# A change to a kernel

A Trainium2 kernel in raw Bass. Each change is traced through the code before it is run; then its result is given, and at the end why.

## The inputs

From the reference program:

~~~python
kernel_name = 'mk_macaron_d1_jaxref_r8_d94de5'
~~~

The reference program's inputs, by name, type and shape:

~~~text
L0_attn_x: float32 [4, 512, 128]
L0_attn_W_attn: float32 [384, 128]
L0_attn_b_attn: float32 [384]
L0_attn_W_proj: float32 [128, 128]
L0_attn_b_proj: float32 [128]
L0_ffn_wqkv: float32 [2, 128, 1536]
L0_ffn_q_scale: float32 [2, 64]
L0_ffn_k_scale: float32 [2, 64]
L0_ffn_wo: float32 [2, 512, 128]
L0_ffn_ln_g: float32 [2, 128]
L0_ffn_ln_b: float32 [2, 128]
L0_ffn_w1: float32 [2, 128, 682]
L0_ffn_b1: float32 [2, 682]
L0_ffn_w2: float32 [2, 341, 128]
L0_ffn_b2: float32 [2, 128]
~~~

## The kernel

This version passes the check below. Parts that the changes do not touch are left out, as marked.

~~~python
import math
import concourse.bass as bass
from concourse import mybir
from contextlib import ExitStack
import numpy as np
BATCH, SEQ, DIM = 4, 512, 128
HEADS, DH, WIN = 8, 64, 64
INNER = HEADS * DH
LAYERS = 2
HID = int(DIM * 4 * 2 / 3)
TILES = SEQ // 128
HB = [114, 114, HID - 228]
HO = [0, 114, 228]
NH, HD = 16, DIM // 16
BIG = -1e30
ARENA = 27216
C_ID, C_CEN, C_ONE, C_F = 0, 128, 256, 384
C_KEPT = C_F + 2 * SEQ
C_MF, C_MS, C_CS, C_CT = (C_KEPT + 128 * i for i in range(4))
C_COS = C_KEPT + 512
C_SIN = C_COS + 2 * SEQ // 2
C_ALL = C_SIN + 2 * SEQ // 2
V_B1, V_B2, V_G, V_B, V_Q, V_V, V_P, V_O = 0, 12, 14, 16, 18, 20, 21, 22
def b1_column(l, a, m):
    return V_B1 + 4 * m + 2 * l + a
# ... lines 26 to 62 left out
def macaron(nc, x, W_attn, b_attn, W_proj, b_proj, wqkv, q_scale, k_scale, wo, ln_g, ln_b,
            w1, b1, w2, b2, cst, out):
    F, BF = mybir.dt.float32, mybir.dt.bfloat16
    FR = mybir.dt.float32r
    ALU, ACT, AX = mybir.AluOpType, mybir.ActivationFunctionType, mybir.AxisListType.X
    ctx = ExitStack()
    with ctx:
        def sb(name, shape, dt=F):
            return ctx.enter_context(nc.sbuf_tensor(name, shape, dt))
        def sem(name):
            return ctx.enter_context(nc.semaphore(name))
        PS = ctx.enter_context(nc.psum_tensor("PS", [128, 8, 512], F))
# ... lines 75 to 79 left out
        C = sb("C", [128, C_KEPT])
# ... lines 81 to 104 left out
        at = [0]
        def carve(*shape):
            n = int(np.prod(shape))
            v = arena[:, at[0]:at[0] + n]
            at[0] += n
            if len(shape) == 2:
                v = v.rearrange("p (a b) -> p a b", a=shape[0])
            if len(shape) == 3:
                v = v.rearrange("p (a b c) -> p a b c", a=shape[0], b=shape[1])
            if len(shape) == 4:
                v = v.rearrange("p (a b c d) -> p a b c d", a=shape[0], b=shape[1], c=shape[2])
            return v
# ... lines 117 to 135 left out
        at[0] = 0
        V_SLOT = TILES * NH * (HD + 1) + 32
# ... lines 138 to 147 left out
        at[0] = beyond
        stacks_0 = carve(2 * NH * SEQ // 2 + V_SLOT)
        assert at[0] <= ARENA
        def stack(k, i):
            n = NH * SEQ // 2
            return (stacks_0, stacks_1)[k][:, i * n:(i + 1) * n]
        def v_slot(k):
            return (stacks_0, stacks_1)[k][:, NH * SEQ:]
        def v_heads(k):
            return v_slot(k)[:, 0:TILES * NH * (HD + 1)].rearrange("p (t h d) -> p t h d", t=TILES, h=NH)
# ... lines 158 to 167 left out
        CS = arena[:, beyond + 1024:beyond + 1024 + C_ALL - C_KEPT]
# ... lines 169 to 173 left out
        rows_zero = sem("rows_zero")
        vecs_ps = sem("vecs_ps")
        vecs_done = sem("vecs_done")
        masks_done = sem("masks_done")
        xt_ps = sem("xt_ps")
        scaled = sem("scaled")
        tables_done = sem("tables_done")
        folded = sem("folded")
        w_ps = sem("w_ps")
        w_done = sem("w_done")
        bias_ps = sem("bias_ps")
        eps_set = sem("eps_set")
        zeroed = sem("zeroed")
        hi_done = sem("hi_done")
        h_ready = sem("h_ready")
        w_hi = sem("w_hi")
        w_split = sem("w_split")
        w_again = sem("w_again")
        qk_done = sem("qk_done")
        qkv_done = sem("qkv_done")
        sq_done = sem("sq_done")
        v_ready = sem("v_ready")
# ... lines 196 to 201 left out
        rotc_done = sem("rotc_done")
        qr_done = sem("qr_done")
        kr_done = sem("kr_done")
        qktr_done = sem("qktr_done")
# ... lines 206 to 213 left out
        rden_done = sem("rden_done")
        pn_done = sem("pn_done")
        pttr_done = sem("pttr_done")
        pta_done = sem("pta_done")
# ... lines 218 to 269 left out
        def y_count(L, b):
            return (L + L // 2) * 4 + b + 1
        def y_after(L, b):
            return (L + 1 + L // 2) * 4 + b + 1
        def tile(L, b, j, back):
            while j < back:
                if isinstance(b, int) and b == 0:
                    if L % 2 == 0:
                        return None
                    L, b = L - 1, BATCH
                b, back = b - 1, back - 4
            return L, b, j - back
        def stages(L, b, j, live):
            return [(L, b, j) if live else None] + [tile(L, b, j, k) if live or j < k else None
                                                   for k in range(1, 5)]
        def windows(t, ahead):
            L, b, j = t
            return 8 * L + 2 * b + (j + ahead) // 2 + 1
        def late(t, n):
            return not isinstance(t[1], int) or num(t) >= n
        def num(t):
            L, b, j = t
            return 16 * L + 4 * b + j
        def norm_index(L, b):
            if L == 1 and isinstance(b, int) and b == BATCH - 1:
                return 12
            return (4 + 4 * L + b) if L < 2 else (SECOND_NORM + 4 + 4 * (L - 2) + b)
        def mid_norm(n):
            return 12 + n if n else 11
        SECOND_NORM = 16
        CENTRE_BANK, VARIANCE_BANK = (3, 4, 5, 6), (0, 1, 2, 7)
        PAIRS, LAG = 8 * BATCH, 4
        STACKED = 16 * (2 * 3 * 3 + 1)
# ... lines 303 to 322 left out
        ROUNDS = PAIRS + LAG
        ROUND = [("scores", 0), ("transposed", 0), ("scores", 1), ("slot", 0), ("scores", 2),
                 ("transposed", 1), ("scores", 3), ("slot", 1), ("transposed", 2), ("scores", 4), ("slot", 2)]
        TAIL = [("pv", 4 * BATCH - 1), ("o", 4 * BATCH - 1), ("y", BATCH - 1), ("project", BATCH - 1)]
        USES = [w for r in range(ROUNDS) for w in slots(r) if w is not None] + TAIL
        def bank_of(what, n):
            early = {"centre": 0, "variance": 1, "q": 0, "k": 1, "v": 2}
            return PS[:, early[what] if n == 0 and what in early else 7, :]
        def freed(what, n):
            return {"centre": (m_hc, n + 1), "variance": (lnr_done, mid_norm(n) + 1),
                    "q": (m_f, 2 * n + 1), "k": (m_f, 2 * n + 2), "v": (m_vp, n + 1),
                    "max": (m_m2, n + 1), "pv": (m_osb, n + 1), "o": (m_yt, n + 1),
                    "y": (m_ya, n + 1), "project": (x_ready, 4 + n + 1)}[what]
        def s_units(n):
            h = 2 * (n % 8)
            return [[(0, h, 3)], [(0, h, 2), (384, h, 0)], [(0, h + 1, 3)],
                    [(0, h + 1, 2), (384, h + 1, 0)], [(0, h, 1), (256, h + 1, 1)]]
        def st_units(n):
            h = 2 * (n % 8)
            return [[(0, 0, h, 0), (1, 0, h, 1), (1, 384, h, 3)],
                    [(2, 0, h + 1, 0), (3, 0, h + 1, 1), (3, 384, h + 1, 3)],
                    [(4, 0, h, 2), (4, 256, h + 1, 2)]]
# ... lines 345 to 376 left out
        def _(sp):
# ... lines 378 to 385 left out
            def stack_max(n):
                b, g = n // 4, n % 4
                sp.wait_ge(m_m4, n + 1)
                for i in range(3):
                    sp.dma_start(qstb[b % 2][72 + i:73 + i, 4 * g:4 * g + 4, :],
                                 mpartb[0:16, i, :]).then_inc(max_stacked[g], 16)
            def stack_parts(b):
                k = b % 2
                sp.wait_ge(zeroed, 2 + min(b, 1))
                if b >= 2:
                    sp.wait_ge(m_st, 24 * (b - 1))
# ... lines 397 to 404 left out
            def window_values(n):
                j = n % 4
                sp.wait_ge(v_ready, n + 1)
                if n >= 2:
                    sp.wait_ge(pv_done, n - 1)
                sp.dma_start(vm[0:64, j % 2, :], v_s[0:64, j, :]).then_inc(vm_done[j % 2], 16)
                sp.dma_start(vm[64:128, j % 2, :], v_s[64:128, (j + 3) % 4, :]).then_inc(vm_done[j % 2], 16)
            sp.wait_ge(zeroed, 1)
            for n in range(8 * BATCH):
                window_values(n)
# ... lines 415 to 421 left out
            for l in range(LAYERS):
                sp.dma_start(wq_in[:, l, :], wqkv[l]).then_inc(w_again, 16)
            sp.wait_ge(zeroed, 4)
            for n in range(8 * BATCH, 16 * BATCH):
                window_values(n)
# ... lines 427 to 433 left out
        def _(pe):
            mm, tr = nc.tensor.matmul, nc.tensor.transpose
            def q_product(t):
                (L, b, j), n = t, num(t)
                pe.wait_ge(h_ready, n + 1)
                if isinstance(b, int) and n in (0, 16, 32):
                    pe.wait_ge(w_split, n // 16 + 1)
                if isinstance(b, int) and n == 0:
                    pe.wait_ge(vecs_done, 1)
                if not (isinstance(b, int) and n == 0):
                    pe.wait_ge(qn_done, n)
                    pe.wait_ge(v_ready, n)
                split_product(qk_ps[:, 0:512], L, j, 0)
            def split_product(out, L, j, c):
                hi, lo = (h_in[:, j % 2, i, :].bitcast(FR) for i in range(2))
                w_hi, w_lo = (w[:, L % 2, 512 * c:512 * c + 512].bitcast(FR) for w in (wqkv_s, wq_low))
                mm(out, hi, w_hi, start=True, stop=False)
                mm(out, hi, w_lo, start=False, stop=False)
                return mm(out, lo, w_hi, start=False, stop=True)
            def kv_products(t):
                L, b, j = t
                split_product(qk_ps[:, 512:1024], L, j, 1).then_inc(qk_done, 1)
                split_product(v_ps, L, j, 2).then_inc(qkv_done, 1)
            def qk_transposes(t):
                (L, b, j), n = t, num(t)
                pe.wait_ge(qr_done, n + 1)
                pe.wait_ge(kr_done, n + 1)
                if isinstance(b, int) and n in (0, 32):
                    pe.wait_ge(hn_done, L // 2 * SECOND_NORM + 4)
                if not (isinstance(b, int) and n < 2):
                    pe.wait_ge(pta_done, n - 1)
                    pe.wait_ge(ptd_done, n - 1)
                for i in range(8):
                    last = tr(tr_ps[:, i * 128:(i + 1) * 128], qr[:, i * 128:(i + 1) * 128], ident)
                last.then_inc(qktr_done, 1)
# ... lines 469 to 491 left out
            def p_transposes(t, newer, behind):
                n = num(t)
                pe.wait_ge(pn_done, n + 1)
                if newer is not None:
                    m = num(newer)
# ... lines 497 to 519 left out
            def project(t):
                L, n = t[0], num(t)
                pe.wait_ge(oev_done, n + 1)
                for k in range(4):
                    last = mm(o_ps[:, 0:128], wo_s[:, L % 2, k, :], oT[:, k, :], start=k == 0, stop=k == 3)
                last.then_inc(wo_done, 1)
            def mlp_centre(t):
                L, b, _ = t
                pe.wait_ge(z_done, num(t) + 1)
                mm(o_ps, centre, zT[:, b, 0:SEQ], start=True, stop=True).then_inc(cen_done, 1)
            def mlp_variance(t):
                q = norm_index(t[0], t[1])
                pe.wait_ge(csq_done, q + 1)
                mm(o_ps, mean, nsq[:, 0, :], start=True, stop=True).then_inc(var_done, 1)
# ... lines 534 to 560 left out
            def step(L, b, j, live=True):
                t0, t1, t2, t3, t4 = stages(L, b, j, live)
                mlp_due = t4 is not None and j == 3
                if t2 is not None:
                    scores(t2)
                if t4 is not None:
                    project(t4)
                if t3 is not None:
                    p_transposes(t3, t2, tile(L, b, j, 5) if j == 0 else None)
                if t0 is not None:
                    q_product(t0)
                if mlp_due:
                    mlp_centre(t4)
                if t0 is not None:
                    kv_products(t0)
                if mlp_due:
                    mlp_variance(t4)
                if t1 is not None:
                    qk_transposes(t1)
                if mlp_due:
                    pe.wait_ge(lnr_done, norm_index(t4[0], t4[1]) + 1)
                if t3 is not None:
                    pv(t3)
                if mlp_due:
                    mlp(t4, num(t0 if live else t4), live)
            def output(b):
                pe.wait_ge(x_ready, 12 + b + 1)
                for i in range(TILES):
                    last = tr(PS[:, b, i * 128:(i + 1) * 128], xT[:, b, i * 128:(i + 1) * 128], ident)
                last.then_inc(out_ps, 1)
            def bank7(what, n):
                i = USES.index((what, n))
                if i:
                    pe.wait_ge(*freed(*USES[i - 1]))
# ... lines 595 to 653 left out
            def st_unit(n, i):
                k = (n // 8) % 2
                if i == 0 and n % 2 == 0:
                    pe.wait_ge(max_stacked[n // 2 % 4], 48 * (n // 8 + 1))
                if n:
                    pe.wait_ge(m_exp, 3 * (n - 1) + i + 1)
                for bank, col, h, kt in st_units(n)[i]:
                    w = SEQ - 128 * kt
                    mm(PS[:, bank, col:col + w], kstb[k][0:96, h, 128 * kt:128 * kt + 128],
                       qstb[k][0:96, h, 128 * kt:SEQ], start=True, stop=False)
                    last = mm(PS[:, bank, col:col + 128], identb, mask_kq, start=False, stop=True)
                last.then_inc(m_st, 1)
            def drain(block_no, j):
                if j == 0:
                    pe.wait_ge(qn_done, 32 * (block_no + 1))
                    pe.wait_ge(v_ready, 32 * (block_no + 1))
                if block_no == 0:
                    for what in {0: ["centre"], 1: [], 2: ["variance"], 3: ["q", "k", "v"]}[j]:
                        slot(what, 0)
                    if j == 3:
                        pe.wait_ge(m_f, 2)
                        pe.wait_ge(m_vp, 1)
                else:
                    if j < 3:
                        output(j)
                    else:
                        pe.wait_ge(out_sb, 3)
            def layers(block_no):
                for L in (2 * block_no, 2 * block_no + 1):
                    for j in range(4):
                        base = block_no * SECOND_NORM
                        if L % 2 == 0 and j == 0:
                            pe.wait_ge(lnr_done, base + 3)
                        step(L, 0, j)
                        if L == 0 and j == 0:
                            weights()
                        if L == 0 and j == 1:
                            pe.wait_ge(folded, 1)
                            pe.wait_ge(masks_done, 1)
                            pe.wait_ge(rest_loaded, 16 * len(load_rest))
                    if L == 0:
                        pe.wait_ge(scaled, 2)
                    with pe.Fori(1, BATCH) as b:
                        for j in range(4):
                            step(L, b, j)
                for j in range(4):
                    drain(block_no, j)
                    step(L, BATCH, j, live=False)
            def norm_centre(b, wait_x):
                pe.wait_ge(x_ready, wait_x + b)
                mm(PS[:, CENTRE_BANK[b], :], centre, xT[:, b, :], start=True, stop=True).then_inc(cen_done, 1)
            def norm_mean(b, base):
                pe.wait_ge(csq_done, base + b + 1)
                mm(PS[:, VARIANCE_BANK[b], :], mean, nsq[:, b, :], start=True, stop=True).then_inc(var_done, 1)
            def small_vectors():
                pe.wait_ge(rows_loaded, 16 * len(load_rows))
                pe.wait_ge(lnr_done, 4)
                tr(PS[:, 2, 0:22], rows[:, :], ident[0:22, 0:22]).then_inc(vecs_ps, 1)
            def weights():
                pe.wait_ge(w1_loaded, 16 * len(load_w1))
                for i in range(4):
                    last = tr(PS[:, 7, i * 128:(i + 1) * 128], wa[:, i, :], ident)
                last.then_inc(w_ps, 1)
                pe.wait_ge(vecs_done, 1)
                pe.wait_ge(hn_done, 1)
# ... lines 719 to 763 left out
        def _(act):
            A = nc.scalar.activation
# ... lines 766 to 768 left out
            def scale_w1():
                act.wait_ge(bias_ps, 1)
                for l in range(LAYERS):
                    A(w1_s[:, l, :], w1_s[:, l, :], ACT.Copy, scale=vecs[:, V_G + l:V_G + l + 1]).then_inc(
                        scaled, 1)
            def squares(t):
                n = num(t)
                act.wait_ge(qk_done, n + 1)
                if not isinstance(t[1], int) or n:
                    act.wait_ge(ss_done, n)
                A(sq, qk_ps, ACT.Square).then_inc(sq_done, 1)
            def v_evict(t):
                n = num(t)
                act.wait_ge(qkv_done, n + 1)
                if not isinstance(t[1], int) or n >= 4:
                    act.wait_ge(pv_done, n - 3)
                    act.wait_ge(vm_done[(t[2] + 1) % 2], 32 * windows(t, -3))
                A(v_s[:, t[2], :], v_ps, ACT.Copy).then_inc(v_ready, 1)
            def norms_of_heads(t):
                n = num(t)
                act.wait_ge(ssc_done, n + 1)
                A(nrm[:, 2, :], nrm[:, 1, :], ACT.Ln, scale=65536.0).then_inc(lnq_done, 1)
                act.wait_ge(lnq_done, n + 1)
                if not isinstance(t[1], int) or n:
                    act.wait_ge(qn_done, n)
                A(rn, nrm[:, 2, :], ACT.Exp, scale=-0.5).then_inc(r_done, 1)
            def q_upper(t):
                n = num(t)
                act.wait_ge(qktr_done, n + 1)
                if isinstance(t[1], int) and n == 0:
                    act.wait_ge(zeroed, 1)
                else:
                    act.wait_ge(sc_done, n)
                A(qz[64:128, 1::2, :], tr_ps[64:128, 0:512].rearrange("p (h n) -> p h n", h=4),
                  ACT.Copy).then_inc(qzhi_done, 1)
            def k_evict(t):
                n = num(t)
                act.wait_ge(qktr_done, n + 1)
                if late(t, 1):
                    act.wait_ge(sc_done, n)
                A(kT[:, t[2] % 2, :, :], tr_ps[:, 512:1024].rearrange("p (h n) -> p h n", h=4),
                  ACT.Copy).then_inc(kt_done, 1)
            def softmax(t, heads):
                (L, b, j), n = t, num(t)
                k = j % 2
                act.wait_ge(max_done if heads[0] else maxlo_done, n + 1)
                if heads[0] == 0 and (not isinstance(b, int) or n >= 2):
                    act.wait_ge(pttr_done, n - 1)
                    act.wait_ge(rden_done, n - 1)
                for h in heads:
                    last = A(p_s[:, k, h, :], sc_ps[:, h * 128:(h + 1) * 128], ACT.Exp,
                             bias=nmax[:, k, h:h + 1], accum_out=den[:, k, h:h + 1])
                if heads[-1] == HEADS - 1:
                    last.then_inc(exp_done, 1)
            def pt_evict(t):
                n = num(t)
                act.wait_ge(pttr_done, n + 1)
                if not isinstance(t[1], int) or n:
                    act.wait_ge(pv_done, n)
                A(pT[:, 0:4, :], tr_ps[:, 0:512].rearrange("p (h n) -> p h n", h=4),
                  ACT.Copy).then_inc(pta_done, 1)
            def o_evict(t):
                n = num(t)
                act.wait_ge(pv_done, n + 1)
                if not isinstance(t[1], int) or n:
                    act.wait_ge(wo_done, n)
                A(oT, o_ps.rearrange("p (k n) -> p k n", k=4), ACT.Copy).then_inc(oev_done, 1)
            def log_deviation(q, src, k):
                act.wait_ge(var_done, q + 1)
                if not isinstance(q, int) or q:
                    act.wait_ge(hn_done, q - k)
                A(rstd[:, k, :], src, ACT.Ln, bias=cc[:, 0:1]).then_inc(lnr_done, 1)
            def inverse_deviation(q, k):
                act.wait_ge(lnr_done, q + 1)
                A(rstd[:, k, :], rstd[:, k, :], ACT.Exp, scale=-0.5).then_inc(rstd_done, 1)
            def block_deviations(base, batches):
                for b in batches:
                    log_deviation(base + b, PS[:, VARIANCE_BANK[b], :], b)
                    inverse_deviation(base + b, b)
            def norm_square(b, base):
                act.wait_ge(cen_done, base + b + 1)
                A(nsq[:, b, :], PS[:, CENTRE_BANK[b], :], ACT.Square).then_inc(csq_done, 1)
            def mlp_squares(t):
                q = norm_index(t[0], t[1])
                act.wait_ge(hc_done, 4 * t[0] + t[1] + 1)
                A(nsq[:, 0, :], hc[:, :], ACT.Square).then_inc(csq_done, 1)
            def mlp(t):
                L, b, _ = t
                nq = 4 * L + b
                for m in range(3):
                    act.wait_ge(g_done, 3 * nq + m + 1)
                    if not (isinstance(nq, int) and nq == 0):
                        act.wait_ge(w2_done, nq)
                    A(u_s[0:HB[m], m, :], PS[0:HB[m], (3, 4, 7)[m], :], ACT.Gelu,
                      bias=vecs[0:HB[m], b1_column(L % 2, 1, m):b1_column(L % 2, 1, m) + 1]).then_inc(gl_done, 1)
                nc.scalar.preload_act_table_set("natural_log_exp_and_others")
            def step(L, b, j, live=True):
                t0, t1, t2, t3, t4 = stages(L, b, j, live)
                mlp_due = t4 is not None and j == 3
                if t2 is not None:
                    softmax(t2, range(0, 4))
                    softmax(t2, range(4, 8))
                if t3 is not None:
                    pt_evict(t3)
                if mlp_due:
                    mlp_squares(t4)
                if t0 is not None:
                    squares(t0)
                if mlp_due:
                    q = norm_index(t4[0], t4[1])
                    log_deviation(q, o_ps, 0)
                    inverse_deviation(q, 0)
                if t1 is not None:
                    q_upper(t1)
                    k_evict(t1)
                if t3 is not None:
                    o_evict(t3)
                if t0 is not None:
                    norms_of_heads(t0)
                    v_evict(t0)
                if mlp_due:
                    mlp(t4)
            def slot(what, n):
# ... lines 892 to 902 left out
                if what == "v":
                    act.wait_ge(m_v, n + 1)
                    if n < 2:
                        act.wait_ge(zeroed, 2 + n)
                    if n >= 2:
                        act.wait_ge(m_pv, 4 * (n - 1))
# ... lines 909 to 921 left out
            def second_part(b):
                act.wait_ge(m_r1, b + 1)
                A(partb[:, 1, :, :], qkf, ACT.Copy).then_inc(m_p2, 1)
            def exp_unit(n, i):
                k = 2 * (n % 3)
                act.wait_ge(m_st, 3 * n + i + 1)
                if i == 0 and n >= 3:
                    act.wait_ge(m_pv, (n - 3) // 2 + 1)
                if i < 2:
                    A(pe_s[:, k + i, 0:1024], PS[:, 2 * i:2 * i + 2, :].rearrange("p a n -> p (a n)"),
                      ACT.Exp).then_inc(m_exp, 1)
                else:
                    A(pe_s[:, k:k + 2, 1024:1280], PS[:, 4, :].rearrange("p (a n) -> p a n", a=2),
                      ACT.Exp).then_inc(m_exp, 1)
            def drain(block_no, j):
                if block_no == 0:
                    for what in {0: [], 1: ["centre"], 2: [], 3: ["variance", "v", "k"]}[j]:
                        slot(what, 0)
                    if j == 3:
                        second_part(0)
                elif j:
                    output(j - 1)
            def output(b):
                act.wait_ge(out_ps, b + 1)
                A(otok[:, b, :], PS[:, b, :], ACT.Copy).then_inc(out_sb, 1)
            def layers(block_no):
                for L in (2 * block_no, 2 * block_no + 1):
                    for j in range(4):
                        step(L, 0, j)
                        if L == 0 and j == 1:
                            scale_w1()
                    with act.Fori(1, BATCH) as b:
                        for j in range(4):
                            step(L, b, j)
                for j in range(4):
                    drain(block_no, j)
                    step(L, BATCH, j, live=False)
            act.wait_ge(eps_set, 1)
# ... lines 960 to 984 left out
        def _(dve):
            V = nc.vector
            def low_part(t):
                (L, b, j), n = t, num(t)
                dve.wait_ge(hi_done, n + 1)
                V.tensor_tensor(h_in[:, j % 2, 1, :].bitcast(FR), yT[:, b, 128 * j:128 * j + 128],
                                h_in[:, j % 2, 0, :], ALU.subtract).then_inc(h_ready, 1)
            def sum_squares(t):
                n = num(t)
                dve.wait_ge(sq_done, n + 1)
                V.reduce_sum(nrm[:, 0, :], sq.rearrange("p (g d) -> p g d", d=DH), AX).then_inc(ss_done, 1)
                dve.wait_ge(ss_done, n + 1)
                if not isinstance(t[1], int) or n:
                    dve.wait_ge(lnq_done, n)
                V.tensor_scalar(nrm[:, 1, :], nrm[:, 0, :], 1e-24, None, ALU.max).then_inc(ssc_done, 1)
            def normalise(t):
                n, k = num(t), t[2] % 2
                dve.wait_ge(r_done, n + 1)
                if late(t, 1):
                    dve.wait_ge(rots_done, n)
                    dve.wait_ge(rotc_done, n)
                V.tensor_tensor(qn.rearrange("p (g d) -> p g d", d=DH),
                                qk_ps.rearrange("p (g d) -> p g d", d=DH),
                                rn.rearrange("p (g o) -> p g o", o=1).broadcast_to((128, 16, DH)),
                                ALU.mult).then_inc(qn_done, 1)
            def rotate(t):
# ... lines 1011 to 1013 left out
                if isinstance(b, int) and n in (0, 16):
                    dve.wait_ge(tables_done, L + 1)
                if late(t, 1):
                    dve.wait_ge(qr_done, n)
                    dve.wait_ge(kr_done, n)
                V.tensor_tensor(rc.rearrange("p (c h d) -> p c h d", c=2, h=HEADS),
# ... lines 1020 to 1022 left out
            def rotated_rest(t):
                n, k = num(t), t[2] % 2
                dve.wait_ge(rotc_done, n + 1)
                dve.wait_ge(rots_done, n + 1)
                if late(t, 1):
                    dve.wait_ge(qktr_done, n)
                V.tensor_tensor(qr[:, 256:1024], rc[:, 256:1024], rs[:, 256:1024],
                                ALU.add).then_inc(kr_done, 1)
            def q_lower(t):
                n = num(t)
                dve.wait_ge(qktr_done, n + 1)
                if isinstance(t[1], int) and n == 0:
                    dve.wait_ge(zeroed, 1)
                else:
                    dve.wait_ge(sc_done, n)
                V.tensor_copy(qz[0:64, 0::2, :],
                              tr_ps[0:64, 0:512].rearrange("p (h n) -> p h n", h=4)).then_inc(qzlo_done, 1)
            def row_max(t, half):
                n, k, h = num(t), t[2] % 2, slice(4 * half, 4 * half + 4)
                dve.wait_ge(sc_done if half else sclo_done, n + 1)
                if not half and (not isinstance(t[1], int) or n >= 2):
                    dve.wait_ge(exp_done, n - 1)
                V.reduce_max(nmax[:, k, h], PS[:, 3 + half, :].rearrange("p (h n) -> p h n", h=4), AX,
                             negate=True).then_inc(max_done if half else maxlo_done, 1)
            def reciprocal(t):
                n, k = num(t), t[2] % 2
                dve.wait_ge(exp_done, n + 1)
                if not isinstance(t[1], int) or n >= 2:
                    dve.wait_ge(pn_done, n - 1)
                V.reciprocal(rden[:, k, :], den[:, k, :]).then_inc(rden_done, 1)
            def pt_evict(t):
                n = num(t)
                dve.wait_ge(pttr_done, n + 1)
                if not isinstance(t[1], int) or n:
                    dve.wait_ge(pv_done, n)
                V.tensor_copy(pT[:, 4:8, :],
                              tr_ps[:, 512:1024].rearrange("p (h n) -> p h n", h=4)).then_inc(ptd_done, 1)
            def residual(t):
                (L, b, j), n = t, num(t)
                dve.wait_ge(wo_done, n + 1)
                lo, up = slice(128 * j, 128 * j + 128), slice(128 * j + 1, 128 * j + 129)
                V.tensor_tensor(zT[0:64, b, lo], o_ps[0:64, 0:128], yT[0:64, b, lo], ALU.add)
                V.tensor_tensor(zT[64:128, b, up], o_ps[64:128, 0:128], yT[64:128, b, up],
                                ALU.add).then_inc(z_done, 1)
            def mlp_copy(t):
                nq = 4 * t[0] + t[1]
                q = norm_index(t[0], t[1])
                dve.wait_ge(cen_done, q + 1)
                V.tensor_copy(hc[:, :], o_ps).then_inc(hc_done, 1)
            def mlp_norm(t):
                q = norm_index(t[0], t[1])
                dve.wait_ge(rstd_done, q + 1)
                V.tensor_tensor(hn[:, :], hc[:, :], rstd[:, 0, :], ALU.mult).then_inc(hn_done, 1)
# ... lines 1076 to 1089 left out
            def block_norm(q, b):
                dve.wait_ge(rstd_done, q + 1)
                bank = CENTRE_BANK[b]
                V.tensor_tensor(yT[0:64, b, 0:SEQ], PS[0:64, bank, :], rstd[0:64, b, :], ALU.mult)
                V.tensor_tensor(yT[64:128, b, 1:SEQ + 1], PS[64:128, bank, :], rstd[64:128, b, :],
                                ALU.mult).then_inc(hn_done, 1)
                dve.wait_ge(hn_done, q + 1)
                V.engine_nop().then_inc(y_ready, 1)
            def tables(l):
                for j in range(TILES):
                    cos, sin = (CS[:, o - C_KEPT + 128 * j:o - C_KEPT + 128 * j + 128]
                                .rearrange("p (c d) -> p c d", c=2) for o in (C_COS, C_SIN))
                    V.tensor_tensor(cosT[:, l, j, :, :], cos, qks[:, l, :, :], ALU.mult)
                    for half in range(2):
                        d, e = slice(32 * half, 32 * half + 32), slice(32 - 32 * half, 64 - 32 * half)
                        last = V.tensor_tensor(sinT[:, l, j, :, d], sin[:, :, d], qks[:, l, :, e], ALU.mult)
                last.then_inc(tables_done, 1)
            def split_w(l):
                V.tensor_copy(wqkv_s[:, l, :].bitcast(FR), wq_in[:, l, :]).then_inc(w_hi, 1)
                dve.wait_ge(w_hi, l + 1)
                V.tensor_tensor(wq_low[:, l, :].bitcast(FR), wq_in[:, l, :], wqkv_s[:, l, :],
                                ALU.subtract).then_inc(w_split, 1)
            def masks():
                V.tensor_copy(cb[:, 0, :], ident)
                V.tensor_copy(cb[:, 1:5, :], CS[:, 0:512].rearrange("p (i n) -> p i n", i=4)).then_inc(
                    masks_done, 1)
            def weights():
                dve.wait_ge(w_ps, 1)
                for c in range(2):
                    V.tensor_copy(wqkT[:, c, :].rearrange("p (d h) -> p h d", d=HD),
                                  PS[:, 7, c * 128:(c + 1) * 128].rearrange("p (h d) -> p h d", d=HD))
                V.tensor_copy(wqkT[:, 2, :], PS[:, 7, 256:384])
                V.tensor_copy(wpT[:, :], PS[:, 7, 384:512]).then_inc(w_done, 1)
            def fold():
                dve.wait_ge(bias_ps, 1)
                dve.wait_ge(vecs_done, 1)
                for m in range(3):
                    r, c = slice(0, HB[m]), slice(4 * m, 4 * m + 4)
                    V.tensor_tensor(vecs[r, c], vecs[r, c], PS[r, 3, c], ALU.add)
                V.tensor_tensor(vecs[:, V_O:V_O + 1], vecs[:, V_P:V_P + 1], PS[:, 3, 12:13],
                                ALU.add).then_inc(folded, 1)
            def step(L, b, j, live=True):
                t0, t1, t2, t3, t4 = stages(L, b, j, live)
                mlp_due = t4 is not None and j == 3
                if t0 is not None and j == 0:
                    low_part(t0)
                first_step = live and j == 0 and L % 2 == 0 and isinstance(b, int) and b == 0
                if first_step:
                    block_norm(L // 2 * SECOND_NORM + 1, 1)
                    if L == 0:
                        masks()
                        tables(0)
                    else:
                        block_norm(L // 2 * SECOND_NORM + 2, 2)
                if t2 is not None:
                    row_max(t2, 0)
                    row_max(t2, 1)
                if mlp_due:
                    residual(t4)
                if t1 is not None:
                    rotate(t1)
                if t3 is not None:
                    pt_evict(t3)
                if mlp_due:
                    mlp_copy(t4)
                if t1 is not None:
                    rotated_rest(t1)
                if t4 is not None and not mlp_due:
                    residual(t4)
                if t2 is not None:
                    reciprocal(t2)
                if t0 is not None and not mlp_due:
                    sum_squares(t0)
                if t1 is not None:
                    q_lower(t1)
                if mlp_due:
                    mlp_norm(t4)
                    if t0 is not None:
                        sum_squares(t0)
                if t0 is not None and j < 3:
                    low_part((L, b, j + 1))
                if t0 is not None:
                    normalise(t0)
                if first_step:
                    if L == 0:
                        block_norm(L // 2 * SECOND_NORM + 2, 2)
                    block_norm(L // 2 * SECOND_NORM + 3, 3)
                if mlp_due:
                    mlp(t4)
            def add_half(b, k):
                dve.wait_ge(y_ready, y_after(2 * k + 1, b))
                V.scalar_tensor_tensor(xT[0:64, b, :], yT[0:64, b, 0:SEQ], 0.5, xT[0:64, b, :],
                                       ALU.mult, ALU.add)
                V.scalar_tensor_tensor(xT[64:128, b, :], yT[64:128, b, 1:SEQ + 1], 0.5, xT[64:128, b, :],
                                       ALU.mult, ALU.add).then_inc(x_ready, 1)
            def slot(what, n):
                bank, g = bank_of(what, n), n % 4
                if what == "variance":
                    q = mid_norm(n)
                    dve.wait_ge(rstd_done, q + 1)
                    if n:
                        dve.wait_ge(m_v, n)
                    V.tensor_tensor(hn[:, :], hc[:, :], rstd[:, 0, :], ALU.mult).then_inc(hn_done, 1)
                if what in ("q", "k"):
                    c = 0 if what == "q" else 1
                    dve.wait_ge(m_qk, 2 * n + c + 1)
                    if n:
                        dve.wait_ge(m_p3, n)
                    V.scalar_tensor_tensor(qkf[:, c, :], bank, vecs[:, V_Q + c:V_Q + c + 1],
                                           C[:, C_F + c * SEQ:C_F + (c + 1) * SEQ], ALU.add,
                                           ALU.mult).then_inc(m_f, 1)
                if what == "max":
                    t = bank[0:16, 0:128]
                    dve.wait_ge(m_t, n + 1)
                    if n:
                        dve.wait_ge(max_stacked[(n - 1) % 4], 48 * ((n - 1) // 4 + 1))
                    V.tensor_scalar(mpartb[0:16, 0, :], t, -1.0, None, ALU.mult).then_inc(m_m1, 1)
                    dve.wait_ge(m_m1, n + 1)
                    V.scalar_tensor_tensor(mres[0:16, :], t, -1.0, mpartb[0:16, 0, :], ALU.mult,
                                           ALU.subtract).then_inc(m_m2, 1)
                    dve.wait_ge(m_m2, n + 1)
                    V.tensor_copy(mpartb[0:16, 1, :], mres[0:16, :]).then_inc(m_m3, 1)
                    dve.wait_ge(m_m3, n + 1)
                    V.tensor_tensor(mpartb[0:16, 2, :], mres[0:16, :], mpartb[0:16, 1, :],
                                    ALU.subtract).then_inc(m_m4, 1)
                if what == "o":
                    dve.wait_ge(m_ot, n + 1)
                    o = bank.rearrange("p (q j e) -> p q j e", q=TILES, j=4)
                    r4 = rec.rearrange("p q (j o) -> p q j o", o=1)
                    if n:
                        dve.wait_ge(m_yt, n)
                    V.reciprocal(r4, o[:, :, :, HD:HD + 1]).then_inc(m_rec, 1)
                    dve.wait_ge(m_rec, n + 1)
                    if g == 0 and n:
                        dve.wait_ge(m_ytt, n // 4)
                    V.tensor_tensor(ytok[:, :, 32 * g:32 * g + 32].rearrange("p q (j e) -> p q j e", j=4),
                                    o[:, :, :, 0:HD], r4.broadcast_to((128, TILES, 4, HD)),
                                    ALU.mult).then_inc(m_yt, 1)
                if what == "project":
                    dve.wait_ge(m_pr, n + 1)
                    V.scalar_tensor_tensor(xT[:, n, :], bank, vecs[:, V_O:V_O + 1], xT[:, n, :],
                                           ALU.add, ALU.add).then_inc(x_ready, 1)
            def max_unit(n, i):
                u, g, c = 5 * n + i, n // 2 % 4, 8 * (n % 2)
                bank, m = PS[:, 5 + u % 2, :], mx[:, g, :]
                dve.wait_ge(m_s, u + 1)
                if i == 0 and n >= 8:
                    dve.wait_ge(m_t, n // 2 - 3)
                if i in (0, 2):
                    o = c + 4 * (i // 2) + 3
                    last = V.reduce_max(m[:, o:o + 1], bank, AX)
                elif i in (1, 3):
                    o = c + 4 * (i // 2)
                    V.reduce_max(m[:, o + 2:o + 3], bank[:, 0:384], AX)
                    last = V.reduce_max(m[:, o:o + 1], bank[:, 384:512], AX)
                else:
                    last = V.reduce_max(m[:, c + 1:c + 6:4], bank.rearrange("p (a n) -> p a n", a=2), AX)
                last.then_inc(m_max, 1)
            def drain(block_no, j):
                if j == 0:
                    for b in range(3):
                        add_half(b, block_no)
                if block_no == 0 and j == 3:
                    for what in ("variance", "q", "k"):
                        slot(what, 0)
                    dve.wait_ge(m_v, 1)
            def layers(block_no):
                for L in (2 * block_no, 2 * block_no + 1):
                    for j in range(4):
                        step(L, 0, j)
                        if L == 0 and j == 0:
                            weights()
                        if L == 0 and j == 1:
                            fold()
                    if L == 0:
                        tables(1)
                        dve.wait_ge(rest_loaded, 16 * len(load_rest))
                        split_w(1)
                    with dve.Fori(1, BATCH) as b:
                        for j in range(4):
                            step(L, b, j)
                for j in range(4):
                    drain(block_no, j)
                    step(L, BATCH, j, live=False)
            V.memset(rows[:, :], 0.0).then_inc(rows_zero, 1)
            V.memset(cc[:, 0:1], 1e-5)
            for b in range(BATCH):
                V.memset(yT[64:128, b, 0:1], 0.0)
                last = V.memset(zT[64:128, b, 0:1], 0.0)
            last.then_inc(eps_set, 1)
            for b in range(BATCH):
                dve.wait_ge(xt_ps, b + 1)
                V.tensor_copy(xT[:, b, :], PS[:, VARIANCE_BANK[b], :]).then_inc(x_ready, 1)
            block_norm(0, 0)
            dve.wait_ge(vecs_ps, 1)
            V.tensor_copy(vecs[:, 0:22], PS[:, 2, 0:22]).then_inc(vecs_done, 1)
            dve.wait_ge(first_loaded, 16 * len(load_first))
            split_w(0)
            layers(0)
            add_half(3, 0)
            for r in range(ROUNDS):
                work = slots(r)
                for kind, i in ROUND:
                    if kind == "scores" and r < PAIRS:
                        max_unit(r, i)
                    if kind == "slot" and work[i] is not None:
                        slot(*work[i])
            slot(*TAIL[1])
            slot(*TAIL[3])
            block_norm(SECOND_NORM, 0)
            layers(1)
            add_half(3, 1)
        @block.gpsimd
        def _(pool):
            P = nc.gpsimd
            def high_part(t):
                (L, b, j), n = t, num(t)
                hi, y = h_in[:, j % 2, 0, :], yT[:, b, 128 * j:128 * j + 128]
                pool.wait_ge(y_ready, y_count(L, b))
                if late(t, 2):
                    pool.wait_ge(qkv_done, n - 1)
                P.tensor_copy(hi.bitcast(FR), y).then_inc(hi_done, 1)
            def sine_part(t):
                (L, b, j), n = t, num(t)
                pool.wait_ge(qn_done, n + 1)
                if isinstance(b, int) and n in (0, 16):
                    pool.wait_ge(tables_done, L + 1)
                if late(t, 1):
                    pool.wait_ge(qr_done, n)
                    pool.wait_ge(kr_done, n)
                for c in (1, 0):
                    src = qn[:, 512 * c:512 * c + 512]
                    base = src.offset
                    swapped = bass.AP(src.tensor, base + 32, [list(src.ap[0]), [64, HEADS], [-32, 2], [1, 32]])
                    last = P.tensor_tensor(
                        rs[:, 512 * c:512 * c + 512].rearrange("p (h a d) -> p h a d", h=HEADS, a=2),
                        swapped,
                        sinT[:, L % 2, j, c, :].rearrange("p (o a d) -> p o a d", o=1, a=2)
                        .broadcast_to((128, HEADS, 2, 32)), ALU.mult)
                last.then_inc(rots_done, 1)
            def rotated_q(t):
                n = num(t)
                pool.wait_ge(rotc_done, n + 1)
                pool.wait_ge(rots_done, n + 1)
                if late(t, 1):
                    pool.wait_ge(qktr_done, n)
                P.tensor_tensor(qr[:, 0:256], rc[:, 0:256], rs[:, 0:256],
                                ALU.add).then_inc(qr_done, 1)
            def normalise(t):
                n, k = num(t), t[2] % 2
                pool.wait_ge(rden_done, n + 1)
                P.tensor_tensor(p_s[:, k, :, :], p_s[:, k, :, :],
                                rden[:, k, :].rearrange("p (h o) -> p h o", o=1).broadcast_to((128, HEADS, 128)),
                                ALU.mult).then_inc(pn_done, 1)
            def step(L, b, j, live=True):
                t0, t1, t2, t3, t4 = stages(L, b, j, live)
                if t0 is not None and j == 0:
                    high_part(t0)
                if t1 is not None:
                    sine_part(t1)
                    rotated_q(t1)
                if t2 is not None:
                    normalise(t2)
                if t0 is not None and j < 3:
                    high_part((L, b, j + 1))
            def set_slot(k):
                P.memset(stack(k, 0)[64:96, :], 0.0)
                P.memset(kstb[k][64:96, :, :], 1.0).then_inc(stack_rows, 1)
                pool.wait_ge(stack_rows, k + 1)
                P.memset(v_slot(k)[:, TILES * NH * (HD + 1):], 0.0)
                P.memset(v_heads(k)[:, :, :, HD:HD + 1], 1.0).then_inc(zeroed, 1)
            def zero_layers():
                P.memset(qz, 0.0)
                P.memset(kT, 0.0)
                P.memset(v_s[:, 3, :], 0.0).then_inc(zeroed, 1)
            def drain(block_no, j):
                if block_no == 0 and j == 0:
                    pool.wait_ge(pn_done, 16 * 2 - 2)
                    pool.wait_ge(qkv_done, 16 * 2)
                    set_slot(0)
            def layers(block_no):
                for L in (2 * block_no, 2 * block_no + 1):
                    for j in range(4):
                        step(L, 0, j)
                    with pool.Fori(1, BATCH) as b:
                        for j in range(4):
                            step(L, b, j)
                for j in range(4):
                    drain(block_no, j)
                    step(L, BATCH, j, live=False)
            pool.wait_ge(rows_zero, 1)
            with nc.allow_non_contiguous_dma("256 biases, reordered"):
                for dst, src in load_rows:
                    pool.dma_start(dst, src).then_inc(rows_loaded, 16)
            zero_layers()
            layers(0)
            def parts(b):
                pool.wait_ge(m_p1, b + 1)
                P.tensor_tensor(qkf, qkf, partb[:, 0, :, :], ALU.subtract).then_inc(m_r1, 1)
                pool.wait_ge(m_p2, b + 1)
                P.tensor_tensor(partb[:, 2, :, :], qkf, partb[:, 1, :, :], ALU.subtract).then_inc(m_p3, 1)
            parts(0)
            pool.wait_ge(x_ready, 8)
            pool.wait_ge(m_p3, 1)
            set_slot(1)
            for b in range(1, BATCH):
                parts(b)
            pool.wait_ge(w_again, 16 * LAYERS)
            P.tensor_tensor(wq_low[:, :, :].bitcast(FR), wq_in, wqkv_s[:, :, :], ALU.subtract).then_inc(w_split, 1)
            pool.wait_ge(m_pv, 4 * BATCH)
            zero_layers()
            layers(1)
_INS = ['L0_attn_x', 'L0_attn_W_attn', 'L0_attn_b_attn', 'L0_attn_W_proj', 'L0_attn_b_proj',
        'L0_ffn_wqkv', 'L0_ffn_q_scale', 'L0_ffn_k_scale', 'L0_ffn_wo', 'L0_ffn_ln_g', 'L0_ffn_ln_b',
        'L0_ffn_w1', 'L0_ffn_b1', 'L0_ffn_w2', 'L0_ffn_b2']
def kernel(**inputs):
    import numpy as _np
    import concourse.bacc as _bacc
    from concourse import mybir as _mybir
    from concourse.bass_utils import run_bass_kernel_spmd as _run
    nc = _bacc.Bacc("TRN2", target_bir_lowering=False, num_devices=1)
    arrays, args = {}, []
    for name in _INS:
        a = _np.ascontiguousarray(inputs[name])
        arrays[f"in_{name}_dram"] = a
        args.append(nc.dram_tensor(f"in_{name}_dram", a.shape, _mybir.dt.from_np(a.dtype), kind="ExternalInput").ap())
    c = constants()
    arrays["constants_dram"] = c
    args.append(nc.dram_tensor("constants_dram", c.shape, _mybir.dt.float32, kind="ExternalInput").ap())
    args.append(nc.dram_tensor("out_0_dram", (BATCH, SEQ, DIM), _mybir.dt.float32, kind="ExternalOutput").ap())
    macaron(nc, *args)
    r = _run(nc, [arrays], core_ids=[0])
    return r.results[0]["out_0_dram"]
~~~

## The check

Each version is built for the chip and then run in the instruction-level simulator with its race detector on. The run must end, and the outputs must be finite and agree with the reference within bounds. A version can fail by a data race, a semaphore race, a deadlock, NaN or inf, wrong values, a read of memory that it has not written, or a refusal by the build. The simulator fills memory that was never written with NaN and refuses most reads of bytes that still belong to an earlier tile.

## Change 1, to the kernel above

~~~diff
--- before.py
+++ after.py
@@ -1362,11 +1362,17 @@
                 P.memset(qz, 0.0)
                 P.memset(kT, 0.0)
                 P.memset(v_s[:, 3, :], 0.0).then_inc(zeroed, 1)
-            def drain(block_no, j):
-                if block_no == 0 and j == 0:
-                    pool.wait_ge(pn_done, 16 * 2 - 2)
-                    pool.wait_ge(qkv_done, 16 * 2)
-                    set_slot(0)
+            def first_slot():
+                pool.wait_ge(vecs_ps, 1)
+                pool.wait_ge(w_ps, 1)
+                pool.wait_ge(masks_done, 1)
+                pool.wait_ge(tables_done, 2)
+                pool.wait_ge(w_split, 2)
+                pool.wait_ge(hi_done, 16)
+                pool.wait_ge(qr_done, 15)
+                pool.wait_ge(pn_done, 14)
+                set_slot(0)
+                pool.wait_ge(zeroed, 2)
             def layers(block_no):
                 for L in (2 * block_no, 2 * block_no + 1):
                     for j in range(4):
@@ -1374,8 +1380,9 @@
                     with pool.Fori(1, BATCH) as b:
                         for j in range(4):
                             step(L, b, j)
+                    if L == 0:
+                        first_slot()
                 for j in range(4):
-                    drain(block_no, j)
                     step(L, BATCH, j, live=False)
             pool.wait_ge(rows_zero, 1)
             with nc.allow_non_contiguous_dma("256 biases, reordered"):
~~~

### Trace

1. The diff, hunk by hunk.
 - Hunk 1 removes the Pool `drain`, with its waits `pn_done` 30 and `qkv_done` 32 and its `set_slot(0)`. It adds `first_slot()`: eight waits, `set_slot(0)`, then a wait on `zeroed` 2.
 - Hunk 2 calls `first_slot()` once after the Pool loop of `L == 0`, and drops `drain(block_no, j)` from the tail loop.
 - Memory touched: `stacks_0`, through `stack(0, 0)`, `kstb[0]`, `v_slot(0)` and `v_heads(0)`. Semaphores incremented there: `stack_rows` and `zeroed`.

2. Bytes of `set_slot(0)`. `stacks_0 = carve(2 * NH * SEQ // 2 + V_SLOT)` is 8192 + (4·16·9 + 32) = 8800 fp32 columns from `beyond`. `stack(0, 0)[64:96, :]` is columns 0..4095. `kstb[0][64:96]`, by its name and use the second stack, is 4096..8191. The V slot is 8192..8799 on all partitions. `CS` is `beyond + 1024` for `C_ALL - C_KEPT` = 512 + 512 + 512 = 1536 columns, so 1024..2559. It overlaps the first memset, and the move brings that memset closer to the readers of `CS`.

3. Who reads `CS`? `masks()` reads columns 0..511 of it and ends with `masks_done`. `tables(0)` and `tables(1)` read `C_COS` and `C_SIN` and end with `tables_done` 1 and 2. In the printed DVE `layers`, `tables(1)` is placed before the `Fori` of L = 0. `pool.wait_ge(masks_done, 1)` and `pool.wait_ge(tables_done, 2)` cover every printed read. An increment on the last instruction of each group stands for the earlier ones, since the Trainium skill's page "PSUM — Partial Sum Buffer" describes VectorE queues as strict FIFO. The load of `CS` comes before those reads.

4. Other setup staging. `rows` is read by the transpose that increments `vecs_ps`. `wa` is read by four transposes whose last increments `w_ps`. `wq_in` is read by `split_w(0)` and `split_w(1)`; each subtraction increments `w_split`, giving 1 and 2, and its copy is fenced by `w_hi`. The new waits name all three. The input transposes behind `xt_ps` precede the vector transpose on PE: `small_vectors` waits for `lnr_done` 4, which needs centre products over an `xT` that DVE wrote after `xt_ps`. So `vecs_ps` 1 also covers the x staging. The declarations of these buffers are left out, so which of them overlap is not shown, but each has a wait.

5. The removed `qkv_done` 32. Was it protecting something layer 1 still reads? `split_product` of layer 1 reads `h_in`, `wqkv_s[:, 1]` and `wq_low[:, 1]`. The second block rebuilds `wq_low` with `P.tensor_tensor(wq_low[:, :, :].bitcast(FR), wq_in, wqkv_s[:, :, :], ALU.subtract)`, so `wq_low` may share memory with something in the mixer. If that something were slot 0, the new memset would destroy the low weights before tiles 16..31. The carves are left out and this cannot be closed from the printed lines. The removed wait also has another use: through the DVE and PE chain it implied `w_split` 2, `tables_done` 2, `masks_done`, `w_ps` and `vecs_ps`, exactly the list that is now explicit.

6. Do other live layer buffers reach slot 0? In the old place, the slot was set at drain j = 0 while tiles 28..31 were still going through scores, softmax, P transposes, PV, projection and the MLP. With only `pn_done` 30 and `qkv_done` 32 waited for, `p_s`, `pT`, `qz`, `kT`, `v_s`, `vm`, `oT`, `hc`, `hn` and `u_s` had to be outside it. `qn`, `rc`, `rs` and `qr` still served tile 31 (stage t1 at drain j = 0), so they are outside too. The buffers not excluded by this argument are those finished at `qkv_done` 32: `h_in`, `wq_low`, and `sq`, whose last read `sum_squares(31)` belongs to the last live step.

7. Values of the three own-engine waits. After the L = 0 loop the last step is b = 3, j = 3, with t0 = 15, t1 = 14, t2 = 13. `high_part` for tile 15 was issued in the step of j = 2, so `hi_done` reaches 16. `rotated_q(14)` gives `qr_done` 15 and `normalise(13)` gives `pn_done` 14. All three are attained before Pool goes on, without overshoot: Pool alone increments them.

8. Can these waits close a cycle? `vecs_ps`, `w_ps`, `masks_done`, `tables_done` 2 and `w_split` 2 come from instructions ahead of, or at the start of, layer 0's loops. DVE issues `tables(1)` and `split_w(1)` before its `Fori`; neither asks for Pool's layer 1. `hi_done`, `qr_done` and `pn_done` depend on layer 0 work already in flight. While Pool stands there, DVE and PE need at most Pool's tile 15 high part before waiting for layer 1 high parts. Nothing waited for lies behind the stall.

9. `zeroed` values. `zero_layers` gives 1, `set_slot(0)` 2, `set_slot(1)` 3, the later `zero_layers` 4: the same sequence. Could a wait for 1 be met by another increment? q_upper, q_lower and `sp.wait_ge(zeroed, 1)` need the first. Could increment 2 land before 1? The memsets in `set_slot` are separated by `pool.wait_ge(stack_rows, k + 1)`, and tile 0 of layer 0 already consumed `zeroed` 1 through `q_upper`, then scores and softmax, before `normalise(0)`, hence before `pn_done` 14. Thus 1 landed first. `stack_rows` is 1 then 2 as before.

10. Inside `set_slot`. The V memsets overlap nothing they depend on: the tail from 576 on and the strided ones column are disjoint. The GPSIMD page of the Trainium skill warns that cores are not ordered between consecutive Pool instructions. Here each memset writes its own bytes, and the added `pool.wait_ge(zeroed, 2)` fences the last before layer 1 goes on. The shapes and engine are unchanged, so legality does not move.

11. Consumers of slot 0. `slot("v", 0)` on ACT waits `zeroed` 2 and `m_v` 1; `stack_parts(0)` on SP waits `zeroed` 2. Both now see it early. Does either write early? `m_v` comes from the drain's v product and SP's remaining waits in `stack_parts` are left out. The stacks' copies of `partb` need `m_f` 2 and the following parts, all after the last drain step starts. For those writes the guard's strength over layer data falls, but they are data-bound to the drain anyway. The max rows written by `stack_max` are at partitions 72..74 and wait for `m_m4`.

12. Later reload: SP refills `wq_in` and Pool reads it after `w_again` 32. Neither moves, and slot 0 is idle by then under waits not changed.

13. Weighing. Deadlock and semaphore race are closed by steps 7 to 9. The riskiest access is the slot 0 memset during layer 1, against the readers of setup data. `tables_done` 2, `masks_done` 1 and `w_split` 2 close it for what is printed. The residual is a left-out carve: if `wq_low`, `h_in` or `sq` lies in `stacks_0`, the result would be a race or wrong values. The printed lines show no such overlap, so the forecast is a pass with that reservation.

Verdict before the run: it passes the check (chance of passing: 72 in 100).

### Result

The version passed the check. It also gave the right result on a Trainium2 chip.

## Why change 1 passed

A near version failed with a data race:

~~~text
RaceCondition: Serialization hazard (Pool instruction with Q7 core 4 writing SBUF partitions 64-79 then Pool instruction with Q7 core 0 writing SBUF partitions 64-79): the earlier instruction is Pool instruction #93 and engine Pool is only synchronized with Pool instructions through #91 when the current instruction issues; two Q7 cores both reading, or both writing, the same 16 SBUF partitions at the same time can corrupt data and hang the Pool engine (seen on trn2 hardware). Make the Pool engine wait for the earlier instruction's completion before it issues the current one.
Earlier instruction:
[cut]
~~~

From that version to this one:

~~~diff
--- before.py
+++ after.py
@@ -1369,5 +1369,9 @@
                 pool.wait_ge(tables_done, 2)
                 pool.wait_ge(w_split, 2)
+                pool.wait_ge(hi_done, 16)
+                pool.wait_ge(qr_done, 15)
+                pool.wait_ge(pn_done, 14)
                 set_slot(0)
+                pool.wait_ge(zeroed, 2)
             def layers(block_no):
                 for L in (2 * block_no, 2 * block_no + 1):
~~~

The easiest break is where `first_slot` follows layer 0's last Pool step. That step ends with `rotated_q(14)` and `normalise(13)`, operands starting at partition 0, so Q7 core 4 writes partitions 64-79. `P.memset(stack(k, 0)[64:96, :], 0.0)` starts at partition 64, so core 0 writes 64-79. Different bytes do not help.

The deciding rule is the message's: two cores both reading, or both writing, the same 16 partitions need a wait on completion or an explicit drain, with cores counted from the start partition. The near version had no Pool-completion wait there. Its message names core 4 then core 0 on 64-79, with #93 pending and synchronisation through #91. Likely #93 is `normalise(13)`; `rotated_q` had already waited for `rots_done`. `pool.wait_ge(pn_done, 14)` waits for the last Pool instruction issued, and `hi_done` 16 and `qr_done` 15 name earlier ones. The kernel before the change had `pool.wait_ge(pn_done, 16 * 2 - 2)` in that role, covering `normalise(29)`.

Inside `set_slot`, `stack_rows` separates the memsets starting at 64 from those starting at 0. The added `zeroed` wait is not shown necessary by this message. Setup readers are fenced by `masks_done`, `tables_done` 2 and `w_split` 2.

The trace in hindsight. The forecast was right, but the trace missed the deciding hazard. Step 7 counted 16, 15 and 14 correctly without saying what the waits protect. Step 10 closed the core warning on "each memset writes its own bytes": true, but the hazard is per 16 partitions. Step 6 is false in listing `sq` among buffers "finished at `qkv_done` 32": that PE count does not wait for `squares(31)` or `sum_squares(31)`. Step 8 is false in "at most Pool's tile 15 high part": DVE and PE also need `rots_done` 15, `qr_done` 15 and `pn_done` 14, all issued before the stall. Steps 5, 6, 11 and 13 rested on left-out carves or lines; the pass settles the overlap doubt of 5 and 13 for the simulator's detector.

To carry over. When Pool work moves, compare the start partitions of neighbouring Pool instructions; where different Q7 cores meet the same 16 partitions, look for a wait on the earlier one's completion, even if the bytes differ.
